# A change to a kernel

A Trainium2 kernel in Tile for eight cores. Each change is traced through the code before it is run; then its result is given, and at the end why.

## The inputs

From the reference program:

~~~python
kernel_name = 'mk_seq_preln_d1_jaxref_r8_a9350a'
~~~

The reference program's inputs, by name, type and shape, before any split over the cores:

~~~text
L0_attn_x: bfloat16 [1, 2048, 128]
L0_attn_Wq: bfloat16 [128, 1024]
L0_attn_bq: bfloat16 [1024]
L0_attn_Wk: bfloat16 [128, 1024]
L0_attn_bk: bfloat16 [1024]
L0_attn_Wv: bfloat16 [128, 1024]
L0_attn_bv: bfloat16 [1024]
L0_attn_Wo: bfloat16 [1024, 128]
L0_attn_bo: bfloat16 [128]
L0_ffn_gate_w: bfloat16 [128, 8]
L0_ffn_w1: bfloat16 [8, 128, 512]
L0_ffn_b1: bfloat16 [8, 512]
L0_ffn_w2: bfloat16 [8, 512, 128]
L0_ffn_b2: bfloat16 [8, 128]
~~~

## The kernel

This version passes the check below.

~~~python
import math
import ml_dtypes
import numpy as np
from concourse import mybir
import concourse.bass as bass
ACT = mybir.ActivationFunctionType
OP = mybir.AluOpType
BF = mybir.dt.bfloat16
F32 = mybir.dt.float32
U32 = mybir.dt.uint32
ENG = mybir.EngineType
GROUPS = [list(range(8))]
ALL = ("core_a", "core_b", "hbm")
def input_shard_spec():
    return {
        "L0_attn_x": (None, ALL, None),
        "L0_ffn_w1": (ALL, None, None),
        "L0_ffn_b1": (ALL, None),
    }
def _tables():
    a = np.arange(2048, dtype=np.float64) * (math.pi / 4096.0)
    cos, tan = np.cos(a), np.tan(a)
    col = np.zeros((8, 128, 6), np.float32)
    row = np.zeros((8, 128, 512), ml_dtypes.bfloat16)
    for r in range(8):
        for t in range(2):
            s = slice(r * 256 + t * 128, r * 256 + t * 128 + 128)
            col[r, :, t] = cos[s]
            col[r, :, 2 + t] = tan[s]
            col[r, :, 4 + t] = 1e-6 / cos[s]
            ratio = 1.0 + tan[s][:, None] * tan[s][None, :]
            row[r, :, 256 + 128 * t:384 + 128 * t] = np.triu(ratio).astype(ml_dtypes.bfloat16)
        row[r, :, 0:256] = tan[r * 256:r * 256 + 256].astype(ml_dtypes.bfloat16)[None, :]
    eye = np.eye(128, dtype=np.float32)
    fold = np.zeros((128, 256), np.float32)
    fold[:, 0:128] = eye - 1.0 / 128.0
    fold[0, 128:256] = 1.0 / 128.0
    return col, row, eye.astype(ml_dtypes.bfloat16), fold.astype(ml_dtypes.bfloat16), eye
def kernel(tc, ins, outs):
    nc = tc.nc
    out = outs[0]
    col_np, row_np, id_np, fold_np, eye_np = _tables()
    col_d = nc.inline_tensor(col_np, name="tab_col")
    row_d = nc.inline_tensor(row_np, name="tab_row")
    id_d = nc.inline_tensor(id_np, name="tab_id")
    fold_d = nc.inline_tensor(fold_np, name="tab_fold")
    eye_d = nc.inline_tensor(eye_np, name="tab_eye")
    order = {ENG.PE, ENG.Activation, ENG.DVE, ENG.Pool, ENG.SP}
    with tc.sbuf_pool(name="sb", bufs=1) as sb, tc.sbuf_pool(name="rot", bufs=4) as rot, \
            tc.psum_pool(name="ps", bufs=1) as psp, tc.manual_schedule(engines=order):
        A0, A1, B0, B1, C0, C1, W0, W1 = range(8)
        gen = [0]
        def bank(b, dtype=F32, shape=None):
            gen[0] += 1
            shape = shape or [128, 1024 if dtype == BF else 512]
            return psp.tile(shape, dtype, name=f"ps{gen[0]}", offset=2048 * b)
        def tl(shape, dtype, name):
            return sb.tile(shape, dtype, name=name)
        def mm(o, lhsT, rhs, start):
            return nc.tensor.matmul(o, lhsT=lhsT, rhs=rhs, start=start, stop=True, skip_group_check=True)
        rc = tl([128, 8, 130], BF, "rc")
        pr_sb = tl([128, 8, 130], BF, "pr_sb")
        w1a = tl([128, 8, 512], BF, "w1a")
        every = [tl([32, 8, 4, 128], BF, f"every{t}") for t in range(2)]
        bkv = tl([128, 512], BF, "bkv")
        nc.gpsimd.memset(bkv[:].bitcast(U32), 0)
        wz = tl([128, 512], BF, "wz")
        nc.vector.memset(wz[:].bitcast(U32), 0)
        mhalf = tl([128, 1], F32, "mhalf")
        nc.vector.memset(mhalf[:], -0.5)
        vcs = [tl([128, 16, 130], BF, f"vcs{t}") for t in range(2)]
        for t in range(2):
            nc.vector.memset(vcs[t][:, :, 64:65], 1.0)
        bp = tl([128, 768], BF, "bp")
        nc.gpsimd.memset(bp[:].bitcast(U32), 0)
        bqp, b1p, b2p = bp[:, 0:128], bp[:, 128:640], bp[:, 640:768]
        pf = tl([128, 8, 130], BF, "pf")
        nc.gpsimd.memset(pf[:, 0, :].bitcast(U32), 0)
        combT = [tl([128, 128], BF, f"combT{t}") for t in range(2)]
        for t in range(2):
            nc.gpsimd.memset(combT[t][:].bitcast(U32), 0)
        def load(eng, shape, dtype, name, src, dst=None):
            t = tl(shape, dtype, name) if dst is None else None
            eng.dma_start(out=t[:] if dst is None else dst, in_=src)
            return t
        x_sb = load(nc.sync, [128, 2, 128], BF, "x_sb", ins["L0_attn_x"][0].rearrange("(t p) d -> p t d", p=128))
        wk = load(nc.scalar, [128, 1024], BF, "wk", ins["L0_attn_Wk"][:, :])
        ident = load(nc.sync, [128, 128], BF, "ident", id_d[:, :])
        load(nc.sync, None, None, None, ins["L0_attn_bk"].ap().rearrange("(a b) -> a b", a=2), bkv[0:2, :])
        wv = load(nc.sync, [128, 1024], BF, "wv", ins["L0_attn_Wv"][:, :])
        pid = nc.scalar.partition_id()
        col = load(nc.scalar, [128, 6], F32, "col", col_d[bass.ds(pid, 1), :, :].squeeze(0))
        bvb = load(nc.sync, [128, 1024], BF, "bvb", ins["L0_attn_bv"][:].unsqueeze(0).broadcast_to((128, 1024)))
        wq = load(nc.sync, [128, 1024], BF, "wq", ins["L0_attn_Wq"][:, :])
        load(nc.sync, None, None, None, ins["L0_attn_bq"].ap().rearrange("(a b) -> a b", a=8), bqp[0:8, :])
        w1o = load(nc.sync, [128, 512], BF, "w1o", ins["L0_ffn_w1"][0])
        load(nc.sync, None, None, None, ins["L0_ffn_b1"][:, :], b1p[0:1, :])
        fold = load(nc.sync, [128, 256], BF, "fold", fold_d[:, :])
        bob = load(nc.sync, [128, 128], BF, "bob", ins["L0_attn_bo"][:].unsqueeze(0).broadcast_to((128, 128)))
        gwb = load(nc.sync, [128, 8], BF, "gwb", ins["L0_ffn_gate_w"][:, :])
        eye = load(nc.sync, [128, 128], F32, "eye", eye_d[:, :])
        load(nc.sync, None, None, None, ins["L0_ffn_b2"][:, :], b2p[0:8, :])
        wo = load(nc.sync, [128, 8, 128], BF, "wo", ins["L0_attn_Wo"].ap().rearrange("(c p) d -> p c d", c=8))
        w2 = tl([128, 8, 4, 128], BF, "w2")
        def load_w2(q):
            s = slice(4 * q, 4 * q + 4)
            nc.sync.dma_start(out=w2[:, s, :, :], in_=ins["L0_ffn_w2"][s].rearrange("e (p c) d -> p e c d", c=4))
        warm = tl([128, 1], F32, "warm")
        nc.scalar.activation(warm[:], mhalf[:], ACT.Gelu)
        row = load(nc.scalar, [128, 512], BF, "row", row_d[bass.ds(pid, 1), :, :].squeeze(0))
        def sel(r, n=128):
            return ident[:, r:r + 1].broadcast_to((128, n))
        dummy = bank(C1)
        for i in range(8):
            mm(dummy[:], wz[:, 0:128], wz[:], True)
        def keep_warm(b, n):
            d = bank(b)
            for i in range(n):
                mm(d[:, 0:256], wz[:, 0:128], wz[:, 0:256], True)
        cc_ctx = tc.collective(replica_groups=GROUPS, sems=5,
                               shared_outs=[rc[:], pr_sb[:], w1a[:], every[0][:], every[1][:]])
        with cc_ctx as cc:
            sem_rc, sem_pr, sem_w1, sem_o0, sem_o1 = cc.sems
            xn = tl([128, 2, 128], BF, "xn")
            xnT = tl([128, 256], BF, "xnT")
            stt = tl([128, 2, 2, 6], F32, "stt")
            mv = tl([128, 2, 2, 2], F32, "mv")
            rs = tl([128, 2, 2], F32, "rs")
            def ln_stats(src, k, t):
                nc.vector.bn_stats(out=stt[:, k, t, :], in_=src)
                nc.vector.bn_aggr(out=mv[:, k, t, :], in_=stt[:, k, t, :])
                nc.vector.tensor_scalar(out=rs[:, k, t:t + 1], in0=mv[:, k, t, 1:2], scalar1=1e-5, scalar2=None, op0=OP.add)
                nc.gpsimd.tensor_tensor(out=rs[:, k, t:t + 1], in0=rs[:, k, t:t + 1], in1=mhalf[:], op=OP.pow)
            def ln_apply(dst, src, k, t):
                nc.vector.tensor_scalar(out=dst, in0=src, scalar1=mv[:, k, t, 0:1], scalar2=rs[:, k, t:t + 1],
                                        op0=OP.subtract, op1=OP.mult)
            for t in range(2):
                ln_stats(x_sb[:, t, :], 0, t)
            kvp = {}
            kvb = {(0, 0, 0): A0, (0, 0, 1): A1, (0, 1, 0): B0, (0, 1, 1): B1,
                   (1, 0, 0): C0, (1, 0, 1): C1, (1, 1, 0): W0, (1, 1, 1): W1}
            def kv_bias(t, kv, h):
                kvp[t, kv, h] = bank(kvb[t, kv, h])
                if kv == 0:
                    mm(kvp[t, kv, h][:], sel(h), bkv[:], True)
            kp = [tl([128, 1024], BF, f"kp{t}") for t in range(2)]
            def vcopy(o, i):
                nc.vector.tensor_copy(out=o, in_=i)
            def kv_mm(t, kv, h):
                ps = kvp[t, kv, h]
                s = slice(512 * h, 512 * h + 512)
                mm(ps[:], xnT[:, 128 * t:128 * t + 128], (wk, wv)[kv][:, s], kv == 1)
                if kv == 0:
                    nc.scalar.activation(kp[t][:, s], ps[:], ACT.Relu, scale=col[:, t:t + 1])
                else:
                    nc.vector.tensor_tensor(out=vcs[t][:, 8 * h:8 * h + 8, 0:64], in0=ps[:].rearrange("p (h d) -> p h d", d=64),
                                            in1=bvb[:, s].rearrange("p (h d) -> p h d", d=64), op=OP.add)
            def v_tan(t, hs=slice(0, 16)):
                nc.vector.tensor_scalar(out=vcs[t][:, hs, 65:130], in0=vcs[t][:, hs, 0:65], scalar1=col[:, 2 + t:3 + t],
                                        scalar2=None, op0=OP.mult)
            def x_tr(t):
                xt = bank((W0, W1)[t], BF)
                nc.tensor.transpose(xt[:, 0:128], xn[:, t, :], ident[:])
                (nc.scalar.copy if t else vcopy)(xnT[:, 128 * t:128 * t + 128], xt[:, 0:128])
            ln_apply(xn[:, 0, :], x_sb[:, 0, :], 0, 0)
            x_tr(0)
            kv_bias(0, 0, 0)
            ln_apply(xn[:, 1, :], x_sb[:, 1, :], 0, 1)
            kv_bias(0, 1, 0)
            kv_mm(0, 1, 0)
            x_tr(1)
            kv_mm(0, 0, 0)
            for t, kv, h in ((0, 1, 1), (0, 0, 1), (1, 1, 0), (1, 0, 0), (1, 1, 1), (1, 0, 1)):
                kv_bias(t, kv, h)
                kv_mm(t, kv, h)
            for h, n in ((0, 8), (8, 4)):
                nc.gpsimd.tensor_tensor(out=vcs[0][:, h:h + n, 65:130], in0=vcs[0][:, h:h + n, 0:65],
                                        in1=col[:, 2:3].unsqueeze(2).broadcast_to((128, n, 65)), op=OP.mult)
            v_tan(1, slice(0, 8))
            v_tan(0, slice(12, 16))
            v_tan(1, slice(8, 16))
            qT = tl([128, 8, 256], BF, "qT")
            qt = tl([128, 8, 256], BF, "qt")
            kT = [tl([128, 8, 128], BF, f"kT{t}") for t in range(2)]
            def q_bias(g, ps):
                mm(ps[:], bqp, ident[:, 2 * g:2 * g + 2].unsqueeze(2).broadcast_to((128, 2, 256)), True)
            bqc = tl([128, 8], F32, "bqc")
            def bq_tr(ps):
                nc.tensor.transpose(ps[:, 0:128], bqp, ident[:])
                nc.scalar.copy(bqc[:], ps[:, 0:8])
            def q_mm(g, ps, first=False):
                for i in range(2):
                    pr = 2 * g + i
                    mm(ps[:, 256 * i:256 * i + 256], wq[:, 128 * pr:128 * pr + 128], xnT[:], first and i == 0)
            def q_act(g, ps):
                nc.scalar.activation(qT[:, 2 * g:2 * g + 2, :], ps[:].rearrange("p (a b) -> p a b", a=2), ACT.Relu)
            def q_pair(pr, ps, dve=False):
                i = ps[:, 256 * (pr % 2):256 * (pr % 2) + 256]
                if dve:
                    nc.vector.tensor_scalar(out=qT[:, pr, :], in0=i, scalar1=bqc[:, pr:pr + 1], scalar2=0.0,
                                            op0=OP.add, op1=OP.max)
                else:
                    nc.scalar.activation(qT[:, pr, :], i, ACT.Relu, bias=bqc[:, pr:pr + 1])
            def q_tan(eng, g):
                s = slice(2 * g, 2 * g + 2)
                eng.tensor_tensor(out=qt[:, s, :], in0=qT[:, s, :],
                                        in1=row[:, 0:256].unsqueeze(1).broadcast_to((128, 2, 256)), op=OP.mult)
            def k_tr(t, ps):
                for pr in range(8):
                    nc.tensor.transpose(ps[:, 128 * pr:128 * pr + 128], kp[t][:, 128 * pr:128 * pr + 128], ident[:])
            def k_copy(t, ps):
                nc.vector.tensor_copy(out=kT[t][:], in_=ps[:].rearrange("p (a b) -> p a b", a=8))
            st_all = tl([128, 8, 130], BF, "st_all")
            st_0 = tl([128, 8, 130], BF, "st_0")
            def st_mm(t, prs, ps, first):
                for i, pr in enumerate(prs):
                    for par in range(2):
                        h = 2 * pr + par
                        mm(ps[64 * par:64 * par + 64, i * 130:i * 130 + 130], kp[t][:, 64 * h:64 * h + 64],
                           vcs[t][:, h, :], first and i == 0)
            def st_copy(dst, prs, ps, copy):
                n = len(prs)
                copy(dst[:, prs[0]:prs[0] + n, :], ps[:, 0:130 * n].rearrange("p (a f) -> p a f", f=130))
            quarter = [range(2 * g, 2 * g + 2) for g in range(4)]
            third = [range(0, 3), range(3, 6), range(6, 8)]
            sbank = [bank(B0), bank(B1), bank(W0), bank(W1)]
            qb = [bank(A0)]
            for t, gs in ((0, (0, 1, 2)), (None, ()), (1, (0, 1)), (0, (3,)), (1, (2, 3))):
                for g in gs:
                    st_mm(t, quarter[g], sbank[g], t == 0)
                if t == 1:
                    for g in gs:
                        st_copy(st_all, quarter[g], sbank[g], nc.scalar.copy if g % 2 else vcopy)
                if t is None:
                    bq_tr(bank(A1, BF))
                    q_mm(0, qb[0], True)
                    q_pair(0, qb[0])
            q_pair(1, qb[0])
            q_tan(nc.gpsimd, 0)
            inc_rc = cc.remote_dma_broadcast_einops(rc[:], st_all[:], remote_sem=sem_rc, rearrange="R p S f -> S p R f")
            cc.wait_inc(sem_rc, inc_rc, acquire=[rc[:]])
            nc.vector.memset(w2[0:1, 0:4, 0, 0:1], 0.0)
            load_w2(0)
            qb += [bank(A1), bank(C1), bank(A0)]
            q_mm(1, qb[1], True)
            for pr in (2, 3):
                q_pair(pr, qb[1], True)
            q_tan(nc.gpsimd, 1)
            q_bias(2, qb[2])
            q_mm(2, qb[2])
            q_act(2, qb[2])
            q_tan(nc.gpsimd, 2)
            ktb = bank(C0, BF)
            k_tr(0, ktb)
            k_copy(0, ktb)
            q_bias(3, qb[3])
            q_mm(3, qb[3])
            q_act(3, qb[3])
            q_tan(nc.gpsimd, 3)
            w1f = tl([128, 512], BF, "w1f")
            o_t, o_8 = [None, None], [None, None]
            def o_slot(t, pr, par):
                if pr < 7:
                    return (0, par), o_t[t][:, par, 65 * pr:65 * pr + 65]
                return (1, par), o_8[t][:, par, 0:65]
            def o_bank7(t):
                o_8[t] = bank((C0, A0)[t], F32, [128, 2, 512])
            def o_banks(t):
                o_t[t] = bank((A0, B0)[t], F32, [128, 2, 512])
            row_mask = [row[:, 256 + 128 * t:384 + 128 * t] for t in range(2)]
            sms = {}
            def sc_mm(t, quad, ps):
                for i in range(4):
                    pr = 4 * quad + i
                    for par in range(2):
                        r = slice(64 * par, 64 * par + 64)
                        mm(ps[par][:, 128 * i:128 * i + 128], kT[t][r, pr, :], qT[r, pr, 128 * t:128 * t + 128], True)
            raws = {}
            def sc_raw(t, quad, ps, pars=(0, 1)):
                for par in pars:
                    raw = raws[t, quad, par] = rot.tile([128, 4, 128], BF, name="sraw")
                    nc.scalar.copy(raw[:], ps[par][:].rearrange("p (a b) -> p a b", a=4))
            def sc_half(t, quad, par, b):
                ps = bank(b)
                r = slice(64 * par, 64 * par + 64)
                for i in range(4):
                    pr = 4 * quad + i
                    mm(ps[:, 128 * i:128 * i + 128], kT[t][r, pr, :], qT[r, pr, 128 * t:128 * t + 128], True)
                return ps
            def sc_mul(t, quad, pool=(), pars=(0, 1)):
                for par in pars:
                    sm = sms[t, quad, par] = rot.tile([128, 4, 128], BF, name="smask")
                    (nc.gpsimd if par in pool else nc.vector).tensor_tensor(
                        out=sm[:], in0=raws[t, quad, par][:], in1=row_mask[t].unsqueeze(1).broadcast_to((128, 4, 128)),
                        op=OP.mult)
            def sc_direct(t, quad, par, ps):
                sm = sms[t, quad, par] = rot.tile([128, 4, 128], BF, name="smask")
                nc.vector.tensor_tensor(out=sm[:], in0=ps[:].rearrange("p (a b) -> p a b", a=4),
                                        in1=row_mask[t].unsqueeze(1).broadcast_to((128, 4, 128)), op=OP.mult)
            def sc_mask(t, quad, ps, pool=(), pars=(0, 1)):
                for par in pars:
                    sc_raw(t, quad, ps, (par,))
                    sc_mul(t, quad, pool, (par,))
            started = set()
            def o_mm(t, pr, par, lhsT, rhs):
                b, o = o_slot(t, pr, par)
                mm(o, lhsT, rhs, (t, b) not in started)
                started.add((t, b))
            def intra(t, prs):
                for pr in prs:
                    quad, i = divmod(pr, 4)
                    for par in range(2):
                        o_mm(t, pr, par, sms[t, quad, par][:, i, :], vcs[t][:, 2 * pr + par, 0:65])
            def inter(t, st, prs):
                ts = slice(128 * t, 128 * t + 128)
                for pr in prs:
                    for qq, f in ((qT, 0), (qt, 65)):
                        for par in range(2):
                            r = slice(64 * par, 64 * par + 64)
                            o_mm(t, pr, par, qq[r, pr, ts], st[r, pr, f:f + 65])
            sc0 = [bank(W0), bank(W1)]
            sc_mm(0, 0, sc0)
            sc_raw(0, 0, sc0)
            sc1 = [bank(B0), bank(B1)]
            sc_mm(0, 1, sc1)
            nc.vector.tensor_tensor(out=rc[:, 1:6:2, :], in0=rc[:, 0:5:2, :], in1=rc[:, 1:6:2, :], op=OP.add)
            nc.vector.tensor_tensor(out=pf[:, 3:5, :], in0=rc[:, 1:2, :].broadcast_to((128, 2, 130)), in1=rc[:, 2:4, :], op=OP.add)
            nc.vector.tensor_tensor(out=rc[:, 6, :], in0=rc[:, 5, :], in1=rc[:, 6, :], op=OP.add)
            nc.vector.tensor_copy(out=pf[:, 1:3, :], in_=rc[:, 0:2, :])
            nc.vector.tensor_tensor(out=pf[:, 5:8, :], in0=pf[:, 4:5, :].broadcast_to((128, 3, 130)), in1=rc[:, 4:7, :], op=OP.add)
            nc.vector.memset(w2[0:1, 4:8, 0, 0:1], 0.0)
            load_w2(1)
            inc_pr = cc.remote_dma_broadcast_einops(pr_sb[:], pf[:], remote_sem=sem_pr, rearrange="R p S f -> S p R f")
            cc.wait_inc(sem_pr, inc_pr, acquire=[pr_sb[:]])
            sc_raw(0, 1, sc1)
            ktb = bank(W0, BF)
            k_tr(1, ktb)
            sc_mul(0, 0)
            sc_mul(0, 1)
            k_copy(1, ktb)
            fb = bank(C1)
            mm(fb[:], fold[:, 0:128], w1o[:], True)
            mm(fb[:], fold[:, 128:256], b1p, False)
            nc.scalar.copy(w1f[:], fb[:])
            inc_w1 = cc.remote_dma_broadcast_einops(w1a[:], w1f[:], remote_sem=sem_w1, repeat="R p f -> S p R f")
            cc.wait_inc(sem_w1, inc_w1, acquire=[w1a[:]])
            o_banks(0)
            o_bank7(0)
            stb = [bank(W1), bank(B0), bank(B1)]
            for g in range(3):
                st_mm(0, third[g], stb[g], True)
            for g in range(3):
                st_copy(st_0, third[g], stb[g], nc.scalar.copy)
            intra(0, range(4))
            inter(0, pr_sb, range(8))
            intra(0, range(4, 8))
            sc10 = [sc_half(1, 0, 0, W0), sc_half(1, 0, 1, W1)]
            sc_raw(1, 0, sc10, (0,))
            sc_mul(1, 0, (0,), (0,))
            o_banks(1)
            gw = tl([128, 8], F32, "gw")
            nc.gpsimd.tensor_copy(out=gw[:], in_=gwb[:])
            o_sb = [tl([128, 16, 64], BF, f"o_sb{t}") for t in range(2)]
            den = [tl([128, 16], F32, f"den{t}") for t in range(2)]
            def n_den(t):
                d = den[t][:].rearrange("p (b a) -> p b a", b=2)[:, :, 0:7]
                o = o_t[t][:, :, 0:455].rearrange("p b (a f) -> p b a f", f=65)[:, :, :, 64]
                nc.vector.tensor_scalar(out=d, in0=o, scalar1=col[:, 4 + t:5 + t], scalar2=None, op0=OP.max)
                nc.vector.reciprocal(d, d)
            def n_den7(t):
                d = den[t][:, 7::8]
                nc.vector.tensor_scalar(out=d, in0=o_8[t][:, :, 64], scalar1=col[:, 4 + t:5 + t], scalar2=None, op0=OP.max)
                nc.vector.reciprocal(d, d)
            def n_part(t, a, b):
                o = o_t[t][:, :, 0:455].rearrange("p b (a f) -> p b a f", f=65)
                d = den[t][:].rearrange("p (b a) -> p b a", b=2)
                nc.vector.tensor_tensor(out=o_sb[t][:, 2 * a:2 * b, :].rearrange("p (a b) d -> p b a d", b=2),
                                        in0=o[:, :, a:b, 0:64],
                                        in1=d[:, :, a:b].unsqueeze(3).broadcast_to((128, 2, b - a, 64)), op=OP.mult)
            def n_last(t):
                nc.vector.tensor_tensor(out=o_sb[t][:, 14:16, :], in0=o_8[t][:, :, 0:64],
                                        in1=den[t][:, 7::8].unsqueeze(2).broadcast_to((128, 2, 64)), op=OP.mult)
            oT = [tl([128, 8, 128], BF, f"oT{t}") for t in range(2)]
            x2 = tl([128, 2, 128], F32, "x2")
            pb = {}
            def tr_o(t, hf):
                of = o_sb[t][:].rearrange("p h d -> p (h d)")
                pb[t, hf] = bank(((W0, A0), (A0, B0))[t][hf], BF)
                for i in range(4):
                    c = 4 * hf + i
                    nc.tensor.transpose(pb[t, hf][:, 128 * i:128 * i + 128], of[:, 128 * c:128 * c + 128], ident[:])
            def cp_o(t, hf):
                (vcopy if hf else nc.scalar.copy)(oT[t][:, 4 * hf:4 * hf + 4, :],
                                                  pb[t, hf][:, 0:512].rearrange("p (a b) -> p a b", a=4))
            yp = {}
            def resid(t):
                yp[t] = bank((C0, A1)[t])
                mm(yp[t][:, 0:128], ident[:], x_sb[:, t, :], True)
                mm(yp[t][:, 0:128], ident[:], bob[:], False)
            def wo_mm(t, hf):
                for c in range(4 * hf, 4 * hf + 4):
                    mm(yp[t][:, 0:128], oT[t][:, c, :], wo[:, c, :], False)
            xn2 = tl([128, 2, 128], F32, "xn2")
            xnT2f = tl([128, 256], F32, "xnT2f")
            xnT2 = tl([128, 256], BF, "xnT2")
            top = tl([128, 2, 8], F32, "top")
            df = tl([128, 2, 4], F32, "df")
            comb = tl([128, 2, 8], F32, "comb")
            m12 = tl([128, 2, 2, 8], F32, "m12")
            lg = {}
            def ln2_a(t):
                ln_stats(yp[t][:, 0:128], 1, t)
            def ln2_b(t):
                ln_apply(xn2[:, t, :], yp[t][:, 0:128], 1, t)
            def ln2_c(t):
                ts = slice(128 * t, 128 * t + 128)
                tp = bank((C1, B1)[t])
                nc.tensor.transpose(tp[:, 0:128], xn2[:, t, :], eye[:])
                nc.scalar.activation(xnT2[:, ts], tp[:, 0:128], ACT.Copy, bias=1.0)
                nc.scalar.copy(xnT2f[:, ts], tp[:, 0:128])
            def x2_copy(t):
                nc.scalar.copy(x2[:, t, :], yp[t][:, 0:128])
            def gate_mm(t):
                lg[t] = bank((C1, B1)[t])[:, 0:8]
                mm(lg[t], xnT2f[:, 128 * t:128 * t + 128], gw[:], True)
            def gate_a(t):
                nc.vector.max(out=top[:, t, :], in_=lg[t])
                nc.vector.tensor_tensor(out=df[:, t, 0:1], in0=top[:, t, 0:1], in1=top[:, t, 1:2], op=OP.subtract)
            def gate_t(t):
                nc.scalar.activation(df[:, t, 1:2], df[:, t, 0:1], ACT.Tanh, scale=0.5)
            def gate_b(t):
                nc.vector.tensor_scalar(out=df[:, t, 2:3], in0=df[:, t, 1:2], scalar1=-0.5, scalar2=0.5, op0=OP.mult, op1=OP.add)
                nc.vector.tensor_scalar(out=m12[:, t, 0, :], in0=lg[t], scalar1=top[:, t, 0:1], scalar2=df[:, t, 1:2],
                                        op0=OP.is_equal, op1=OP.mult)
                nc.vector.tensor_scalar(out=m12[:, t, 1, :], in0=lg[t], scalar1=top[:, t, 1:2], scalar2=df[:, t, 2:3],
                                        op0=OP.is_ge, op1=OP.mult)
                nc.vector.tensor_tensor(out=comb[:, t, :], in0=m12[:, t, 0, :], in1=m12[:, t, 1, :], op=OP.add)
            def b2_tr(t):
                ps = bank(A1)
                nc.tensor.transpose(ps[0:8, 0:128], comb[:, t, :], eye[:])
                nc.vector.tensor_copy(out=combT[t][0:8, :], in_=ps[0:8, 0:128])
            def b2_mm(t):
                ps = bank(A1)
                mm(ps[:, 0:128], combT[t][:], b2p, True)
                nacc = rot.tile([128, 128], F32, name="acc")[:]
                nc.vector.tensor_tensor(out=nacc, in0=ps[:, 0:128], in1=acc[2 * t], op=OP.add)
                acc[2 * t] = nacc
            hsl = {}
            hpl = {}
            acc = {t: x2[:, t, :] for t in range(2)}
            mine = [tl([128, 128], BF, f"mine{t}") for t in range(2)]
            ypl = {}
            def e_h(t, e, gelu=True):
                ps = hpl[t, e] = bank((W0, W1)[e % 2] if 8 * t + e < 4 else (B0, W0, W1)[(8 * t + e - 4) % 3])
                for c in range(4):
                    mm(ps[:, 128 * c:128 * c + 128], w1a[:, e, c::4], xnT2[:, 128 * t:128 * t + 128], True)
                if gelu:
                    e_g(t, e)
            def e_g(t, e):
                hs = rot.tile([128, 4, 128], BF, name="hs")
                nc.scalar.activation(hs[:], hpl[t, e][:].rearrange("p (a b) -> p a b", a=4), ACT.Gelu)
                hsl[t, e] = hs
            def e_y(t, e):
                ps = ypl[t, e] = bank((C0, A0, C1)[(8 * t + e) % 3])
                for c in range(4):
                    mm(ps[:, 0:128], hsl[t, e][:, c, :], w2[:, e, c, :], c == 0)
            def e_acc(t, e, chain=None):
                chain = t if chain is None else chain
                nacc = mine[t][:] if e == 7 else rot.tile([128, 128], F32, name="acc")[:]
                if chain in acc:
                    nc.vector.scalar_tensor_tensor(out=nacc, in0=ypl[t, e][:, 0:128], scalar=comb[:, t, e:e + 1],
                                                   in1=acc[chain], op0=OP.mult, op1=OP.add)
                else:
                    nc.vector.tensor_scalar(out=nacc, in0=ypl[t, e][:, 0:128], scalar1=comb[:, t, e:e + 1], scalar2=None,
                                            op0=OP.mult)
                acc[chain] = nacc
            def e_last(t, e):
                hb = [bank(b) for b in (W1, B1)]
                for i in range(2):
                    for c in range(2):
                        mm(hb[i][:, 128 * c:128 * c + 128], w1a[:, e, 2 * i + c::4], xnT2[:, 128 * t:128 * t + 128], True)
                hs = [rot.tile([128, 2, 128], BF, name="hs2") for i in range(2)]
                for i in range(2):
                    nc.scalar.activation(hs[i][:], hb[i][:, 0:256].rearrange("p (a b) -> p a b", a=2), ACT.Gelu)
                def y():
                    ps = ypl[t, e] = bank(B0)
                    for c in range(4):
                        mm(ps[:, 0:128], hs[c // 2][:, c % 2, :], w2[:, e, c, :], c == 0)
                return y
            n_den(0)
            n_part(0, 0, 4)
            n_den7(0)
            n_part(0, 4, 7)
            n_last(0)
            sc_raw(1, 0, sc10, (1,))
            sc_mul(1, 0, (1,), (1,))
            inter(1, st_0, range(4))
            tr_o(0, 0)
            cp_o(0, 0)
            sc = sc_half(1, 1, 1, W1)
            sc_raw(1, 1, {1: sc}, (1,))
            inter(1, st_0, range(4, 7))
            inter(1, pr_sb, range(2))
            tr_o(0, 1)
            cp_o(0, 1)
            resid(0)
            wo_mm(0, 0)
            sc = sc_half(1, 1, 0, C1)
            sc_raw(1, 1, {0: sc}, (0,))
            wo_mm(0, 1)
            sc_mul(1, 1, (), (1,))
            ln2_a(0)
            sc_mul(1, 1, (), (0,))
            inter(1, pr_sb, range(2, 7))
            intra(1, range(4))
            o_bank7(1)
            inter(1, st_0, [7])
            inter(1, pr_sb, [7])
            intra(1, range(4, 8))
            keep_warm(W0, 3)
            ln2_b(0)
            x2_copy(0)
            ln2_c(0)
            keep_warm(W0, 3)
            n_den(1)
            n_den7(1)
            n_last(1)
            n_part(1, 0, 4)
            e_h(0, 0)
            e_h(0, 1)
            gate_mm(0)
            gate_a(0)
            n_part(1, 4, 7)
            gate_t(0)
            tr_o(1, 0)
            cp_o(1, 0)
            e_h(0, 2)
            e_y(0, 0)
            tr_o(1, 1)
            cp_o(1, 1)
            gate_b(0)
            e_acc(0, 0)
            resid(1)
            e_h(0, 3)
            e_y(0, 1)
            wo_mm(1, 0)
            wo_mm(1, 1)
            ln2_a(1)
            e_acc(0, 1)
            e_h(0, 4)
            e_y(0, 2)
            e_acc(0, 2)
            ln2_b(1)
            e_h(0, 5)
            e_y(0, 3)
            e_acc(0, 3)
            e_h(0, 6)
            e_y(0, 4)
            e_acc(0, 4)
            e_h(0, 7)
            e_y(0, 5)
            e_acc(0, 5)
            ln2_c(1)
            x2_copy(1)
            e_y(0, 6)
            e_acc(0, 6)
            e_y(0, 7)
            e_h(1, 0)
            gate_mm(1)
            gate_a(1)
            gate_t(1)
            e_h(1, 1)
            b2_tr(0)
            gate_b(1)
            e_h(1, 2)
            b2_mm(0)
            e_acc(0, 7)
            def send(t, sem):
                inc = cc.remote_dma_broadcast_einops(every[t][:], mine[t][:], remote_sem=sem,
                                                     repeat="R (p b) d -> S p R b d", sizes={"b": 4})
                cc.wait_inc(sem, inc, acquire=[every[t][:]])
                nc.sync.dma_start(out=out[0].rearrange("(r t p b) d -> t p r (b d)", r=8, t=2, b=4)[t],
                                  in_=every[t][:].rearrange("p r b d -> p r (b d)"))
            send(0, sem_o0)
            for e in range(7):
                e_y(1, e)
                e_acc(1, e, 2 if e in (1, 3) else 1)
                if e < 4:
                    e_h(1, e + 3)
                elif e == 4:
                    last = e_last(1, 7)
                if e == 1:
                    b2_tr(1)
                if e == 3:
                    b2_mm(1)
                if e == 4:
                    tot = rot.tile([128, 128], F32, name="acc")[:]
                    nc.vector.tensor_tensor(out=tot, in0=acc[1], in1=acc[2], op=OP.add)
                    acc[1] = tot
            last()
            e_acc(1, 7)
            send(1, sem_o1)
~~~

## The check

Each version is built for the chip and then run in the instruction-level simulator with its race detector on. The run must end, and the outputs must be finite and agree with the reference within bounds. A version can fail by a data race, a semaphore race, a deadlock, NaN or inf, wrong values, a read of memory that it has not written, or a refusal by the build. The simulator fills memory that was never written with NaN and refuses most reads of bytes that still belong to an earlier tile. Tile gives a tile its slot at its first write; tiles of one tag take their slots in the order in which the code first writes them, while other ready work may be reordered; a deadlock over slots is found when the kernel is built.

## Change 1, to the kernel above

~~~diff
--- before.py
+++ after.py
@@ -205,6 +205,8 @@
                 s = slice(2 * g, 2 * g + 2)
                 eng.tensor_tensor(out=qt[:, s, :], in0=qT[:, s, :],
                                         in1=row[:, 0:256].unsqueeze(1).broadcast_to((128, 2, 256)), op=OP.mult)
+            def qp_tan(pr):
+                nc.gpsimd.tensor_tensor(out=qt[:, pr, :], in0=qT[:, pr, :], in1=row[:, 0:256], op=OP.mult)
             def k_tr(t, ps):
                 for pr in range(8):
                     nc.tensor.transpose(ps[:, 128 * pr:128 * pr + 128], kp[t][:, 128 * pr:128 * pr + 128], ident[:])
@@ -235,10 +237,11 @@
                     bq_tr(bank(A1, BF))
                     q_mm(0, qb[0], True)
                     q_pair(0, qb[0])
+                    qp_tan(0)
             q_pair(1, qb[0])
-            q_tan(nc.gpsimd, 0)
             inc_rc = cc.remote_dma_broadcast_einops(rc[:], st_all[:], remote_sem=sem_rc, rearrange="R p S f -> S p R f")
             cc.wait_inc(sem_rc, inc_rc, acquire=[rc[:]])
+            qp_tan(1)
             nc.vector.memset(w2[0:1, 0:4, 0, 0:1], 0.0)
             load_w2(0)
             qb += [bank(A1), bank(C1), bank(A0)]
@@ -246,13 +249,13 @@
             for pr in (2, 3):
                 q_pair(pr, qb[1], True)
             q_tan(nc.gpsimd, 1)
+            ktb = bank(C0, BF)
+            k_tr(0, ktb)
+            k_copy(0, ktb)
             q_bias(2, qb[2])
             q_mm(2, qb[2])
             q_act(2, qb[2])
             q_tan(nc.gpsimd, 2)
-            ktb = bank(C0, BF)
-            k_tr(0, ktb)
-            k_copy(0, ktb)
             q_bias(3, qb[3])
             q_mm(3, qb[3])
             q_act(3, qb[3])
@@ -333,27 +336,28 @@
             inc_pr = cc.remote_dma_broadcast_einops(pr_sb[:], pf[:], remote_sem=sem_pr, rearrange="R p S f -> S p R f")
             cc.wait_inc(sem_pr, inc_pr, acquire=[pr_sb[:]])
             sc_raw(0, 1, sc1)
+            fb = bank(C1)
+            mm(fb[:], fold[:, 0:128], w1o[:], True)
+            mm(fb[:], fold[:, 128:256], b1p, False)
             ktb = bank(W0, BF)
             k_tr(1, ktb)
             sc_mul(0, 0)
             sc_mul(0, 1)
             k_copy(1, ktb)
-            fb = bank(C1)
-            mm(fb[:], fold[:, 0:128], w1o[:], True)
-            mm(fb[:], fold[:, 128:256], b1p, False)
             nc.scalar.copy(w1f[:], fb[:])
             inc_w1 = cc.remote_dma_broadcast_einops(w1a[:], w1f[:], remote_sem=sem_w1, repeat="R p f -> S p R f")
             cc.wait_inc(sem_w1, inc_w1, acquire=[w1a[:]])
             o_banks(0)
             o_bank7(0)
             stb = [bank(W1), bank(B0), bank(B1)]
-            for g in range(3):
+            for g in range(2):
                 st_mm(0, third[g], stb[g], True)
-            for g in range(3):
                 st_copy(st_0, third[g], stb[g], nc.scalar.copy)
             intra(0, range(4))
             inter(0, pr_sb, range(8))
             intra(0, range(4, 8))
+            st_mm(0, third[2], stb[2], True)
+            st_copy(st_0, third[2], stb[2], nc.scalar.copy)
             sc10 = [sc_half(1, 0, 0, W0), sc_half(1, 0, 1, W1)]
             sc_raw(1, 0, sc10, (0,))
             sc_mul(1, 0, (0,), (0,))
@@ -499,8 +503,7 @@
             cp_o(0, 0)
             sc = sc_half(1, 1, 1, W1)
             sc_raw(1, 1, {1: sc}, (1,))
-            inter(1, st_0, range(4, 7))
-            inter(1, pr_sb, range(2))
+            inter(1, pr_sb, range(4))
             tr_o(0, 1)
             cp_o(0, 1)
             resid(0)
@@ -511,7 +514,8 @@
             sc_mul(1, 1, (), (1,))
             ln2_a(0)
             sc_mul(1, 1, (), (0,))
-            inter(1, pr_sb, range(2, 7))
+            inter(1, pr_sb, range(4, 7))
+            inter(1, st_0, range(4, 7))
             intra(1, range(4))
             o_bank7(1)
             inter(1, st_0, [7])
~~~

### Trace

**Step 1. The hunks in order.**
- H1 adds `qp_tan(pr)`: a Pool multiply of `qT[:, pr, :]` with `row[:, 0:256]` into `qt[:, pr, :]`.
- H2 calls `qp_tan(0)` after `q_pair(0, qb[0])`, drops `q_tan(nc.gpsimd, 0)`, and calls `qp_tan(1)` after the `rc` broadcast and its `wait_inc`.
- H3 moves `k_tr(0)`/`k_copy(0)` (bank C0, `kT[0]`) ahead of `q_bias(2)`/`q_mm(2)` (bank C1).
- H4 moves the two `fb` matmuls (bank C1) ahead of `k_tr(1, ktb)` (bank W0). The copy to `w1f` stays.
- H5 makes st_0 thirds 0 and 1 run as matmul, copy, matmul, copy on W1 and B0. Third 2 (bank B1) goes after `intra(0, range(4, 8))`.
- H6 puts `inter(1, pr_sb, range(4))` where st_0 pairs 4..6 and pr_sb pairs 0..1 stood.
- H7 puts `inter(1, pr_sb, range(4, 7))` and then `inter(1, st_0, range(4, 7))` before `intra(1, range(4))`.

**Step 2. Operands of `qp_tan`.** `qt[:, pr, :]` and `qT[:, pr, :]` are [128, 256] bf16, and `row[:, 0:256]` is [128, 256]. All are in SBUF, so Pool may touch them. The old call covered pairs 0 and 1 with `slice(2 * g, 2 * g + 2)` at g = 0. The new calls cover 0 and 1, and g = 1, 2, 3 still cover 2..7. All eight pairs of `qt` are therefore written before `inter(0, pr_sb, range(8))`.

**Step 3. Does `qp_tan(0)` read a half-made `qT`?** The loop element `(None, ())` runs `bq_tr`, `q_mm(0, qb[0], True)`, `q_pair(0, qb[0])`, then `qp_tan(0)`. `q_pair(0)` writes `qT[:, 0, :]` on ScalarE with bias `bqc[:, 0:1]`, itself written by `bq_tr`. The Pool read is a tracked read of that write. `q_pair(1)` writes another range, and it is issued before `qp_tan(1)`.

**Step 4. Can `qp_tan(1)` behind the collective wait form a cycle?** If the wait sits on the Pool queue, `qp_tan(1)` runs after `rc` has arrived. The broadcast reads `st_all` only, and `st_all` comes from `kp` and `vcs` through ScalarE and VectorE copies. None of those reads `qt`. The first reader of `qt` is `inter(0, pr_sb, ...)`, which needs the second broadcast and hence `rc` in any case. `q_tan(nc.gpsimd, 1)` also stands behind that wait. Where the wait instruction is placed is not printed, but neither placement gives an edge from `qt` back to the broadcast.

**Step 5. H3, bank C0.** The previous owner of C0 is `kvp[1, 0, 0]`, read by the Relu into `kp[1]`. `ktb` follows it, is filled by eight transposes of 128 bf16 columns (1024 × 2 = 2048 bytes, one bank), and is read by `k_copy(0, ktb)` on VectorE. `q_mm(2)` writes C1, whose previous owner is `kvp[1, 0, 1]`. The next C0 owner is `o_8[0]`, first written much later. `kp[0]` is complete, since `st_mm(0, ...)` has read it already. `kT[0]` is written earlier than before, and its readers `sc_mm(0, 0)` and `sc_mm(0, 1)` still come after. VectorE's order is `q_pair(2)`, `q_pair(3)`, `k_copy(0)`, with no dependence on `q_act(2)`. No cycle results.

**Step 6. H4, bank C1.** Who holds C1 when `fb` is first written? `qb[2]`, last read by `q_act(2, qb[2])`, which is ahead on ScalarE. The matmuls have start True then False over the same 512 columns, so the second adds. `w1o`, `fold` and `b1p` are loaded at the top. `nc.scalar.copy(w1f[:], fb[:])` reads the bank before `o_8[0]` (C0 and C1) is first written by pair 7 in `inter(0, ...)`. The moved pair waits for nothing that `k_tr(1)` supplies. `ktb` on W0 waits for `sc_raw(0, 0, sc0)`, also ahead on ScalarE.

**Step 7. H5, coverage and banks.** Trips g = 0 and 1 write `st_0` pairs 0..2 (390 columns on W1) and 3..5 (390 on B0). The moved call writes pairs 6 and 7 (260 columns on B1) through `st_copy(st_0, third[2], stb[2], ...)`. All eight pairs are written. The first reader, `inter(1, st_0, range(4))`, uses pairs 0..3. The readers of 6 and 7 are in H7 and the `[7]` call, both later than the copy.

Does a new B1 owner step in before `stb[2]` is written? `stb[2]` is created early and its first write is now after `intra(0, range(4, 8))`. Between them only A0/A1 and C0/C1 are written, as `o_t[0]` and `o_8[0]`. The earlier B1 owner is `sc1[1]`, released by `sc_raw(0, 1, sc1)`. The later owner is `o_t[1]` on B0/B1, created after the moved copy and first written in `inter(1, st_0, range(4))`. Lifetimes do not interleave.

**Step 8. H5, start flags.** In `st_mm`, start is `first and i == 0`. For i = 0, par 0 writes partitions 0..63 and par 1 writes 64..127. The Trainium skill (PSUM) says that a `first_mm` matmul clears bits in the bank only for the quadrants it writes, so par 1 leaves par 0's bits alone. For i = 1, bits at columns 130..259 are clear and the write overwrites. `kp[0]` and `vcs[0]` are not rewritten in between.

**Step 9. H5, waits across engines.** ScalarE now holds copy 2 before `sc_raw(1, 0, sc10, (0,))`. Copy 2 waits for PE, and PE waits at `inter(0, pr_sb, ...)` for the second exchange and at `intra(0, ...)` for the four `smask` tiles. Those come from `sc_mul(0, 0)` and `sc_mul(0, 1)`, whose `sraw` tiles ScalarE has issued already. The exchange needs `pf`, from VectorE work ahead of them. `w1f` is copied on ScalarE before any st_0 copy, so the `w1` broadcast does not wait either.

The fifth `sraw` takes the slot freed by `sc_mul(0, 0)`. The fifth `smask` takes the slot freed by `intra(0, range(4))`. Both releases precede it on their queues. W1 for `sc_half(1, 0, 1, W1)` is freed by copy 0. No instruction waits on a later one of its own queue.

**Step 10. H6 and H7, the sums of row block 1.** st_0 gets pairs 0..3, then 4..6, then 7. pr_sb gets 0..3, 4..6, 7. `intra` gets 0..3 and 4..7. Each contribution occurs once.

Is a start flag lost? `started` gains (1, (0, 0)) and (1, (0, 1)) at pair 0 of `inter(1, st_0, range(4))`, unchanged. Pair 4 is first touched by pr_sb at columns 260..324 with its bit clear, so it overwrites, and the later st_0 matmul adds. Outputs have M = 128, so all four quadrants are set alike. Pair 7 ends at `o_8[1]`, whose order is untouched.

**Step 11. H6 and H7, row tiles.** In `inter`, par 0 uses rows 0..63 into the first bank and par 1 uses rows 64..127 into the second. The reordering keeps that pairing, so in `inter` no bank gets two different 64-row tiles. `tr_o(0, 1)` on A0 still waits for the `n_*` reads of `o_t[0]`. `o_8[1]` on A0/A1 is still created after `cp_o(0, 1)`. `n_den(1)` and `n_part(1, ...)` follow all the sums.

**Step 12. Weighing.** No fault was found. Coverage of `qt`, `st_0` and the block 1 sums is complete, and the bank owners stay in sequence. The riskiest new access is the late write of `stb[2]` on B1. It is closed by `st_copy(st_0, third[2], stb[2], nc.scalar.copy)` standing before `o_banks(1)` and before the first `inter(1, st_0, ...)`. What remains is the unprinted placement of the collective's waits around `qp_tan(1)`. The forecast is that the version will pass.

Verdict before the run: it passes the check (chance of passing: 92 in 100).

### Result

The version passed the check.

## Why change 1 passed

A near version deadlocked:

~~~text
concourse.bass_interp.DeadlockException: Deadlock detected!
Tile ps35_469 (needed by I-499, InstMatmult from kernel.py::60) is waiting for a slot of tag 'offset=4096 bytes=4096 bufs=1 align_bytes=32' of pool 'ps' (bufs=1); live tiles on the bytes of that tag's free slots: ps32_388.
If tiles on the same bytes must be live at the same time, give one of them other bytes, for example with offset= or a larger ring window.
Core 0, ins I-500, InstMatmult from kernel.py::60 deadlocked waiting for instruction I-499, InstMatmult from kernel.py::60 to start in instruction I-500
[cut]
~~~

From that version to this one:

~~~diff
--- before.py
+++ after.py
@@ -357,8 +357,9 @@
             inter(0, pr_sb, range(8))
             intra(0, range(4, 8))
+            st_mm(0, third[2], stb[2], True)
+            st_copy(st_0, third[2], stb[2], nc.scalar.copy)
             sc10 = [sc_half(1, 0, 0, W0), sc_half(1, 0, 1, W1)]
             sc_raw(1, 0, sc10, (0,))
             sc_mul(1, 0, (0,), (0,))
-            st_mm(0, third[2], stb[2], True)
             o_banks(1)
             gw = tl([128, 8], F32, "gw")
@@ -501,5 +502,4 @@
             tr_o(0, 0)
             cp_o(0, 0)
-            st_copy(st_0, third[2], stb[2], nc.scalar.copy)
             sc = sc_half(1, 1, 1, W1)
             sc_raw(1, 1, {1: sc}, (1,))
~~~

The place that could most easily break is bank B1. `stb[2]` sits there, and `o_banks(1)` gives `o_t[1]` both B0 and B1 (4096 bytes from offset 4096). Its first write is the first matmul of `inter(1, st_0, range(4))`.

Counting the `bank()` calls from `dummy` as ps1 makes `stb[2]` ps32 and `o_t[1]` ps35, the two tiles in the message. In the near version `st_copy(st_0, third[2], stb[2], nc.scalar.copy)` came after `cp_o(0, 0)`. ScalarE's fixed order put `cp_o(0, 0)` first. That copy needs `tr_o(0, 0)`, which PE issues after the `inter` matmuls. The first of those, I-499, needed the slot that only the later `st_copy` frees: a closed cycle. I-500 is reported waiting for I-499 to start.

Here the copy directly follows its `st_mm`, before `sc10` and before that `inter`. It needs only matmuls already ahead on PE, so ps32 is released before ps35 is wanted. The pre-change kernel likewise copied all three thirds before `intra(0, range(4))`.

The rule comes from the message and the code: under the manual order, a tile's last reader must not depend on work behind the first write of the tile that takes its bytes.

The trace in hindsight. The forecast was right. Step 7 decided it, with step 12 naming the closing line and step 9 checking ScalarE against PE.

Step 7 is false in "Between them only A0/A1 and C0/C1 are written": after `stb[2]` is created, the first two `st_mm` calls also write W1 and B0. B1 stays untouched, so its conclusion stands.

Step 4 left open where the collective's wait sits. By default `cc.wait_inc` executes nothing and holds no engine; later accesses to the `rc` named in `acquire=` wait. `qp_tan(1)` touches no `rc`, so that doubt is closed independently of the run. The pass settles the simulator's view of the reordered `inter` calls, not their behaviour on a chip (not run).

To carry over. When a PSUM evacuation is delayed in a manually ordered kernel, find the next tile on any of its bytes, including two-bank tiles. Then check that the evacuating copy needs nothing queued behind that tile's first write.
